# A change to a kernel

A Trainium2 kernel in Tile for eight cores. Each change is traced through the code before it is run; then its result is given, and at the end why.

## The inputs

From the reference program:

~~~python
kernel_name = 'mk_seq_preln_d1_jaxref_r8_eccf03'
~~~

The reference program's inputs, by name, type and shape, before any split over the cores:

~~~text
L0_attn_hidden_states: bfloat16 [1, 1024, 512]
L0_attn_qkv_w: bfloat16 [12288, 512]
L0_attn_out_w: bfloat16 [512, 4096]
L0_attn_gate_w: bfloat16 [4096, 512]
L0_attn_norm_w: bfloat16 [4096]
L0_ffn_W_gate: bfloat16 [512, 8]
L0_ffn_b_gate: bfloat16 [8]
L0_ffn_W_e: bfloat16 [8, 512, 512]
L0_ffn_b_e: bfloat16 [8, 512]
~~~

## The kernel

This version passes the check below.

~~~python
import numpy as np
import ml_dtypes
from concourse import mybir
import concourse.bass as bass
F32 = mybir.dt.float32
BF16 = mybir.dt.bfloat16
F16 = mybir.dt.float16
ACT = mybir.ActivationFunctionType
OP = mybir.AluOpType
ENG = mybir.EngineType
GROUPS = [list(range(8))]
AX = ("core_a", "core_b", "hbm")
H = 4
C = 128
NCH = 8
EPS = 1e-5
PF = 528
def input_shard_spec():
    return {
        "L0_attn_qkv_w": (AX, None),
        "L0_attn_out_w": (None, AX),
        "L0_attn_gate_w": (AX, None),
        "L0_attn_norm_w": (AX,),
    }
def _tables():
    heads = 32
    base = 1.0 / 2.0 ** (8.0 / heads)
    factor = 1.0 - 1 / (32 - 1 + 1e-05) + 1e-05
    slope = (base ** (np.arange(heads) + 1.0)) * factor
    i = np.arange(C)
    diff = i[None, :] - i[:, None]
    mask = np.where(diff[None] >= 0, np.exp(-slope[:, None, None] * np.maximum(diff, 0)[None]), 0.0)
    kdec = np.exp(-slope[:, None] * (C - 1 - i)[None])
    qdec = np.exp(-slope[:, None] * (i + 1)[None])
    bd = np.exp(-slope * C)
    tab = np.zeros((8, 128, H * C + 8), np.float32)
    qd = np.zeros((8, 128, H * C), np.float32)
    for r in range(8):
        hs = slice(r * H, r * H + H)
        tab[r, :, : H * C] = mask[hs].transpose(1, 0, 2).reshape(128, H * C)
        tab[r, :, H * C : H * C + H] = kdec[hs].T
        tab[r, :, H * C + H :] = bd[hs][None]
        qd[r] = qdec[hs].reshape(1, H * C)
    p = np.arange(128)
    selr = np.zeros((128, 2, 2, 16), np.float32)
    for c in range(2):
        selr[:, c, c, :] = p[:, None] % 16 == np.arange(16)[None]
    selr = selr.reshape(128, 2, 32)
    same = (p[:, None] % 32 == np.arange(32)[None]).astype(np.float32)
    cb = np.concatenate(
        [np.eye(128, dtype=np.float32), selr.reshape(128, 64), np.tile(selr, (1, 1, 4)).reshape(128, 256), same], 1)
    avg = 0.25 * (p[:, None] % 32 == p[None] % 32)
    m8 = 0.5 * (np.arange(8)[None] % 4 == (p // 32)[:, None])
    cf = np.concatenate([avg, m8, -avg], 1).astype(np.float32)
    return tab, qd.astype(ml_dtypes.bfloat16), cb.astype(ml_dtypes.bfloat16), cf
def kernel(tc, ins, outs):
    nc = tc.nc
    x = ins["L0_attn_hidden_states"]
    qkv_w, out_w = ins["L0_attn_qkv_w"], ins["L0_attn_out_w"]
    gate_w, norm_w = ins["L0_attn_gate_w"], ins["L0_attn_norm_w"]
    w_gate, b_gate = ins["L0_ffn_W_gate"], ins["L0_ffn_b_gate"]
    w_e, b_e = ins["L0_ffn_W_e"], ins["L0_ffn_b_e"]
    out = outs[0]
    tab_np, qd_np, cb_np, cf_np = _tables()
    tab_d = nc.inline_tensor(tab_np, name="dectab")
    qd_d = nc.inline_tensor(qd_np, name="qdectab")
    cb_d = nc.inline_tensor(cb_np, name="cbtab")
    cf_d = nc.inline_tensor(cf_np, name="cftab")
    with (
        tc.sbuf_pool(name="const", bufs=1) as cp,
        tc.sbuf_pool(name="work", bufs=2) as wp,
        tc.psum_pool(name="pp", bufs=2) as pp,
        tc.psum_pool(name="pa", bufs=1) as pa,
    ):
        cb = cp.tile([128, 480], BF16, name="cb")
        ident = cb[:, 0:128]
        selr = cb[:, 128:192].rearrange("p (c m) -> p c m", c=2)
        selr4 = cb[:, 192:448].rearrange("p (c m) -> p c m", c=2)
        same = cb[:, 448:480]
        cf = cp.tile([128, 264], F32, name="cf")
        avg, m8, navg = cf[:, 0:128], cf[:, 128:136], cf[:, 136:264]
        id16 = cp.tile([128, 128], F16, name="id16")
        xr = x[0].rearrange("(q c p) d -> q p c d", p=128, c=2)
        xt = [cp.tile([128, 2, 512], BF16, name=f"xt{q}") for q in range(4)]
        wn = [cp.tile([128, H, 512], BF16, name=f"wn{t}") for t in range(4)]
        own = cp.tile([128, 4, 512], BF16, name="own")
        qkv_r = qkv_w[:, :].rearrange("(h t d) k -> t d h k", t=3, d=128)
        nc.scalar.dma_start(out=cb[:, 0:128], in_=cb_d[:, 0:128])
        nc.sync.dma_start(out=xt[0][:, 0, :], in_=xr[0][:, 0, :])
        nc.sync.dma_start(out=wn[1][:, 0:2, :], in_=qkv_r[1][:, 0:2, :])
        nc.sync.dma_start(out=wn[1][:, 2:4, :], in_=qkv_r[1][:, 2:4, :])
        nc.scalar.dma_start(out=xt[0][:, 1, :], in_=xr[0][:, 1, :])
        nc.sync.dma_start(out=wn[0][:, 0:2, :], in_=qkv_r[0][:, 0:2, :])
        nc.sync.dma_start(out=wn[0][:, 2:4, :], in_=qkv_r[0][:, 2:4, :])
        nc.sync.dma_start(out=wn[2][:], in_=qkv_r[2])
        nc.sync.dma_start(out=wn[3][:], in_=gate_w[:, :].rearrange("(h d) k -> d h k", d=128))
        nc.sync.dma_start(out=xt[1][:], in_=xr[1])
        pid = nc.sync.partition_id()
        tab = cp.tile([128, H * C + 8], F32, name="tab")
        nc.sync.dma_start(out=tab[:], in_=tab_d[bass.ds(pid, 1), :, :].rearrange("r p f -> (r p) f"))
        nw = cp.tile([128, H], BF16, name="nw")
        with nc.allow_non_contiguous_dma(reason="512 norm weights"):
            nc.sync.dma_start(out=nw[:], in_=norm_w[:].rearrange("(h d) -> d h", d=128))
        nc.sync.dma_start(out=own[:], in_=out_w[:, :].rearrange("(b n) e -> n b e", n=128))
        qdt = cp.tile([128, H * C], BF16, name="qdt")
        nc.sync.dma_start(out=qdt[:], in_=qd_d[bass.ds(pid, 1), :, :].rearrange("r p f -> (r p) f"))
        for q in (2, 3):
            nc.sync.dma_start(out=xt[q][:], in_=xr[q])
        nc.sync.dma_start(out=cf[:], in_=cf_d[:, :])
        nc.sync.dma_start(out=cb[:, 128:480], in_=cb_d[:, 128:480])
        wg = cp.tile([128, 4, 8], BF16, name="wg")
        with nc.allow_non_contiguous_dma(reason="router weights"):
            nc.sync.dma_start(out=wg[:], in_=w_gate[:, :].rearrange("(k p) e -> p k e", p=128))
        bg = cp.tile([1, 8], BF16, name="bg")
        nc.sync.dma_start(out=bg[:], in_=b_gate[:].rearrange("(o e) -> o e", o=1))
        be = cp.tile([1, 8 * 512], BF16, name="be")
        nc.sync.dma_start(out=be[:], in_=b_e[:, :].rearrange("(o e) h -> o (e h)", o=1))
        xown = cp.tile([128, 4, 128], BF16, name="xown")
        xo = x[0].rearrange("(q c s t) (j f) -> s c j t q f", q=4, c=2, s=8, t=16, j=4)
        for j in range(4):
            for c in range(2):
                nc.sync.dma_start(
                    out=xown[j * 32 + c * 16 : j * 32 + c * 16 + 16, :, :],
                    in_=xo[bass.ds(pid, 1), c, j, :, :, :].rearrange("s t q f -> (s t) q f"),
                )
        we = []
        for e in range(8):
            t = cp.tile([128, 4, 512], BF16, name=f"we{e}")
            nc.sync.dma_start(out=t[:], in_=w_e[e].rearrange("(k p) h -> p k h", p=128))
            we.append(t)
        ones = cp.tile([128, 512], BF16, name="ones")
        nc.vector.memset(ones[:], 1.0)
        mhalf = cp.tile([128, 1], F32, name="mhalf")
        nc.vector.memset(mhalf[:], -0.5)
        eps2 = cp.tile([128, 2], F32, name="eps2")
        nc.vector.memset(eps2[:, 0:1], 0.0)
        nc.vector.memset(eps2[:, 1:2], EPS)
        nc.vector.tensor_copy(id16[:], ident)
        warm = cp.tile([128, 8], F32, name="warm")
        nc.scalar.activation(warm[:], ones[:, 0:8], ACT.Silu)
        wT = [cp.tile([128, 4, 512], BF16, name=f"wT{t}") for t in range(4)]
        owT = cp.tile([128, H, 512], F16, name="owT")
        xnT = [cp.tile([128, 4, 256], F16, name=f"xnT{q}") for q in range(4)]
        qT, kT, gt, vv = {}, {}, {}, {}
        part = [cp.tile([128, 2, PF], BF16, name=f"part{q}") for q in range(4)]
        recv = [cp.tile([128, 2, PF], BF16, name=f"recv{q}") for q in range(4)]
        gath = [cp.tile([32, 8, 512], BF16, name=f"gath{q}") for q in range(4)]
        for q in range(4):
            nc.gpsimd.memset(part[q][:, :, 512:PF], 0.0)
        nws = cp.tile([128, H], F32, name="nws")
        flip = [0]
        def evac(dst, src):
            flip[0] ^= 1
            if flip[0]:
                nc.vector.tensor_copy(dst, src)
            else:
                nc.scalar.copy(dst, src)
        def pow_rsqrt(dst):
            nc.gpsimd.tensor_tensor(dst, dst, mhalf[:], OP.pow)
        lnt = {}
        def keep_warm(n):
            ps = pa.tile([128, 512], F32, name="po")
            for _ in range(n):
                nc.tensor.matmul(ps[:], lhsT=ones[:, 0:128], rhs=ones[:], start=True, stop=True)
        def ln_a(q, c):
            st = wp.tile([128, 6], F32, name="st")
            mv = wp.tile([128, 2], F32, name=f"mv{c}")
            rs = wp.tile([128, 1], F32, name=f"rs{c}")
            nc.vector.bn_stats(st[:], xt[q][:, c, :])
            nc.vector.bn_aggr(mv[:], st[:])
            nc.vector.tensor_scalar(rs[:], mv[:, 1:2], EPS, None, OP.add)
            pow_rsqrt(rs[:])
            lnt[q, c] = mv, rs
        def ln_b(q, c):
            mv, rs = lnt[q, c]
            xn = wp.tile([128, 512], F16, name=f"xn{c}")
            nc.vector.tensor_scalar(xn[:], xt[q][:, c, :], mv[:, 0:1], rs[:], OP.subtract, OP.mult)
            lnt[q, c] = xn
        def tr_x(q, c, pool=pp, tag="proj"):
            ps = pool.tile([128, 4, 128], F16, name=tag)
            for k in range(4):
                nc.tensor.transpose(ps[:, k, :], lnt[q, c][:, k * 128 : (k + 1) * 128], id16[:])
            nc.vector.tensor_copy(xnT[q][:, :, c * 128 : (c + 1) * 128], ps[:])
        def tr_w(t, i, pool, tag, eng):
            ps = pool.tile([128, 4, 256], BF16, name=tag)
            for h in range(2):
                for k in range(4):
                    nc.tensor.transpose(
                        ps[:, k, h * 128 : (h + 1) * 128],
                        wn[t][:, 2 * i + h, k * 128 : (k + 1) * 128], ident)
            dst = wT[t][:, :, i * 256 : (i + 1) * 256]
            if eng:
                nc.scalar.copy(dst, ps[:])
            else:
                nc.vector.tensor_copy(dst, ps[:])
        def tr_o(h0):
            ps = pp.tile([128, 2, 512], BF16, name="proj")
            for h in range(2):
                for b in range(4):
                    nc.tensor.transpose(
                        ps[:, h, b * 128 : (b + 1) * 128],
                        own[:, b, (h0 + h) * 128 : (h0 + h + 1) * 128], ident)
            for h in range(2):
                nc.vector.tensor_scalar(owT[:, h0 + h, :], ps[:, h, :], nws[:, h0 + h : h0 + h + 1], None, OP.mult)
        def proj_t(q, t, i):
            ps = pp.tile([128, 2, 256], F32, name="proj")
            for h in range(2):
                for k in range(4):
                    nc.tensor.matmul(
                        ps[:, h, :], lhsT=wT[t][:, k, (2 * i + h) * 128 : (2 * i + h + 1) * 128],
                        rhs=xnT[q][:, k, :], start=(k == 0), stop=(k == 3))
            if t == 3:
                if i == 0:
                    gt[q] = wp.tile([128, H, 256], F32, name="gt")
                nc.scalar.activation(gt[q][:, 2 * i : 2 * i + 2, :], ps[:], ACT.Tanh, scale=0.5)
            else:
                d = (qT, kT)[t]
                if i == 0:
                    d[q] = wp.tile([128, H, 256], BF16, name=f"qk{t}")
                nc.scalar.activation(d[q][:, 2 * i : 2 * i + 2, :], ps[:], ACT.Silu)
        def proj_v(q, c):
            ps = pp.tile([128, 512], F32, name="proj")
            for k in range(4):
                nc.tensor.matmul(ps[:], lhsT=xnT[q][:, k, c * 128 : (c + 1) * 128],
                                 rhs=wT[2][:, k, :], start=(k == 0), stop=(k == 3))
            vv[q, c] = wp.tile([128, 512], BF16, name=f"vv{c}")
            nc.scalar.activation(vv[q, c][:], ps[:], ACT.Silu)
        kvs = {}
        T = {}
        mask = tab[:, 0 : H * C]
        def s1(c):
            q, o = c // 2, (c % 2) * 128
            sc = pa.tile([128, H, 128], F32, name="sc")
            for h in range(H):
                nc.tensor.matmul(sc[:, h, :], lhsT=kT[q][:, h, o : o + 128], rhs=qT[q][:, h, o : o + 128],
                                 start=True, stop=True)
            scT = wp.tile([128, H, 128], BF16, name="scT")
            nc.vector.tensor_tensor(scT[:].rearrange("p h i -> p (h i)"), sc[:].rearrange("p h i -> p (h i)"), mask, OP.mult)
            T["sc", c] = scT
            if c > 0:
                qd = wp.tile([128, H, 128], BF16, name="qd")
                nc.gpsimd.tensor_tensor(qd[:], qT[q][:, :, o : o + 128], qdt[:].rearrange("p (h i) -> p h i", h=H), OP.mult)
                T["qd", c] = qd
            if c < NCH - 1:
                kt = pa.tile([128, H, 128], BF16, name="kt")
                for h in range(H):
                    nc.tensor.transpose(kt[:, h, :], kT[q][:, h, o : o + 128], ident)
                kd = wp.tile([128, H, 128], BF16, name="kd")
                for h in range(H):
                    nc.scalar.mul(kd[:, h, :], kt[:, h, :], tab[:, H * C + h : H * C + h + 1])
                T["kd", c] = kd
        def s2(c):
            if c == NCH - 1:
                return
            v, kd = vv[c // 2, c % 2], T["kd", c]
            pk = pa.tile([128, H, 128], F32, name="pk")
            for h in range(H):
                nc.tensor.matmul(pk[:, h, :], lhsT=kd[:, h, :], rhs=v[:, h * 128 : (h + 1) * 128], start=True, stop=True)
            new = wp.tile([128, H, 128], BF16, name="kv", bufs=3)
            if c == 0:
                nc.vector.tensor_copy(new[:], pk[:])
            else:
                nc.vector.tensor_tensor(new[:], pk[:], T["od", c][:], OP.add)
            kvs[c + 1] = new
            if c + 1 < NCH - 1:
                od = wp.tile([128, H, 128], F32, name="od")
                nc.gpsimd.tensor_tensor(
                    od[:], new[:], tab[:, H * C + H : H * C + 2 * H].unsqueeze(2).to_broadcast([128, H, 128]), OP.mult)
                T["od", c + 1] = od
        def s3(c):
            q, o = c // 2, (c % 2) * 128
            v, scT, old = vv[q, c % 2], T["sc", c], kvs.get(c)
            at = pa.tile([128, H, 128], F32, name="at")
            for h in range(H):
                nc.tensor.matmul(at[:, h, :], lhsT=v[:, h * 128 : (h + 1) * 128], rhs=scT[:, h, :],
                                 start=True, stop=(old is None))
                if old is not None:
                    nc.tensor.matmul(at[:, h, :], lhsT=old[:, h, :], rhs=T["qd", c][:, h, :], start=False, stop=True)
            sq = wp.tile([128, H, 128], BF16, name="sq")
            nc.scalar.activation(sq[:], at[:], ACT.Square)
            g = wp.tile([128, H, 128], BF16, name="g")
            nc.vector.scalar_tensor_tensor(g[:], gt[q][:, :, o : o + 128], 1.0, at[:], OP.add, OP.mult)
            T["g", c], T["sq", c] = g, sq
        def s4(c):
            q = c // 2
            g, sq = T["g", c], T["sq", c]
            po = pa.tile([128, 512], F32, name="po")
            for h in range(H):
                nc.tensor.matmul(po[:], lhsT=g[:, h, :], rhs=owT[:, h, :], start=(h == 0), stop=(h == H - 1))
            ss = pa.tile([128, 1], F32, name="sm")
            for h in range(H):
                nc.tensor.matmul(ss[:], lhsT=sq[:, h, :], rhs=ones[:, 0:1], start=(h == 0), stop=(h == H - 1))
            p = part[q]
            nc.scalar.copy(p[:, c % 2, 0:512], po[:])
            nc.vector.tensor_copy(p[:, c % 2, 512:513], ss[:])
            nc.vector.tensor_tensor(p[:, c % 2, 513:514], ss[:], p[:, c % 2, 512:513], OP.subtract)
        def send(q):
            inc = cc.remote_dma_broadcast_einops(
                recv[q][:], part[q][:], remote_sem=cc.sems[q], rearrange="R (S t) c f -> S (R t) c f",
                sizes={"t": 16})
            cc.wait_inc(cc.sems[q], inc, acquire=[recv[q][:]])
        def m1a(q):
            r = recv[q]
            m1p = pa.tile([128, 132], F32, name="sm")
            o2, s2p = m1p[:, 0:128], m1p[:, 128:129]
            for c in range(2):
                for i in range(2):
                    nc.tensor.matmul(s2p, lhsT=selr4[:, c, :], rhs=r[:, c, 512 + i : 513 + i],
                                     start=(c + i == 0), stop=(c + i == 2))
            for c in range(2):
                for j in range(4):
                    nc.tensor.matmul(o2[32 * j : 32 * j + 32, :], lhsT=selr[:, c, :], rhs=r[:, c, j * 128 : (j + 1) * 128],
                                     start=(c == 0), stop=(c == 1), tile_position=(0, 32 * j))
            sv = wp.tile([128, 1], F32, name="sv")
            nc.vector.tensor_scalar(sv[:], s2p, 4096.0 * EPS, None, OP.add)
            pow_rsqrt(sv[:])
            T["o2", q], T["sv", q] = o2, sv
        def m1b(q):
            y = wp.tile([128, 128], F32, name="y")
            nc.vector.scalar_tensor_tensor(y[:], T["o2", q], T["sv", q][:], xown[:, q, :], OP.mult, OP.add)
            st = wp.tile([128, 6], F32, name="st2")
            nc.vector.bn_stats(st[:], y[:])
            mq = wp.tile([128, 2], F32, name="mq")
            nc.vector.bn_aggr(mq[:], st[:])
            nc.vector.scalar_tensor_tensor(mq[:, 1:2], mq[:, 0:1], mq[:, 0:1], mq[:, 1:2], OP.mult, OP.add)
            T["y", q], T["mq", q] = y, mq
        def m2a(q):
            mp = pa.tile([128, 4], F32, name="sm")
            nc.tensor.matmul(mp[:, 0:2], lhsT=avg, rhs=T["mq", q][:], start=True, stop=True)
            nc.tensor.matmul(mp[:, 2:3], lhsT=navg, rhs=T["mq", q][:, 0:1], start=True, stop=True)
            ms = wp.tile([128, 2], F32, name="ms")
            nc.vector.tensor_tensor(ms[:], mp[:, 0:2], eps2[:], OP.add)
            vr = wp.tile([128, 1], F32, name="vr")
            nc.vector.scalar_tensor_tensor(vr[:], mp[:, 2:3], ms[:, 0:1], ms[:, 1:2], OP.mult, OP.add)
            pow_rsqrt(vr[:])
            T["ms", q], T["vr", q] = ms, vr
        def m2b(q):
            yn = wp.tile([128, 128], F16, name="yn")
            nc.vector.tensor_scalar(yn[:], T["y", q][:], T["ms", q][:, 0:1], T["vr", q][:], OP.subtract, OP.mult)
            T["yn", q] = yn
        def m3(q):
            pt = pa.tile([128, 128], F16, name="kt")
            nc.tensor.transpose(pt[:], T["yn", q][:], id16[:])
            ynT = wp.tile([128, 4, 32], F16, name="ynT")
            nc.vector.tensor_copy(ynT[:].rearrange("p j t -> p (j t)"), pt[:])
            T["ynT", q] = ynT
        def m4z(q, g):
            z = pp.tile([128, 512], F32, name="proj")
            for i in range(4):
                e = 4 * g + i
                nc.tensor.matmul(z[32 * i : 32 * i + 32, :], lhsT=ones[0:1, 0:32], rhs=be[:, e * 512 : (e + 1) * 512],
                                 start=True, stop=False, tile_position=(0, 32 * i))
            T["z", q, g] = z
        def m4(q, g):
            ynT, z = T["ynT", q], T["z", q, g]
            for k in range(4):
                for i in range(4):
                    nc.tensor.matmul(z[32 * i : 32 * i + 32, :], lhsT=ynT[:, k, :], rhs=we[4 * g + i][:, k, :],
                                     start=False, stop=(k == 3), tile_position=(0, 32 * i))
            r = wp.tile([128, 512], BF16, name=f"r{g}")
            nc.scalar.activation(r[:], z[:], ACT.Relu)
            T["r", q, g] = r
        def m5(q):
            lg = pa.tile([128, 8], F32, name="sm")
            ynT = T["ynT", q]
            for i in range(4):
                nc.tensor.matmul(lg[32 * i : 32 * i + 32, :], lhsT=ones[0:1, 0:32], rhs=bg[:], start=True, stop=False,
                                 tile_position=(0, 32 * i))
            for k in range(4):
                for i in range(4):
                    nc.tensor.matmul(lg[32 * i : 32 * i + 32, :], lhsT=ynT[:, k, :], rhs=wg[:, k, :],
                                     start=False, stop=(k == 3), tile_position=(0, 32 * i))
            top = wp.tile([128, 8], F32, name="top")
            nc.vector.max(top[:], lg[:])
            ew = wp.tile([128, 8], F32, name="ew")
            nc.vector.scalar_tensor_tensor(ew[:], lg[:], top[:, 1:2], m8, OP.is_ge, OP.mult)
            w2 = wp.tile([128, 2], F32, name="w2")
            nc.vector.reduce_sum(w2[:], ew[:].rearrange("p (g e) -> p g e", g=2), axis=mybir.AxisListType.X)
            selw = wp.tile([128, 2, 32], BF16, name="selw")
            for g in range(2):
                nc.vector.tensor_scalar(selw[:, g, :], same, w2[:, g : g + 1], None, OP.mult)
            T["selw", q] = selw
        def m6(q):
            selw = T["selw", q]
            mo = pa.tile([128, 128], F32, name="po")
            for g in range(2):
                for j in range(4):
                    nc.tensor.matmul(mo[32 * j : 32 * j + 32, :], lhsT=selw[:, g, :], rhs=T["r", q, g][:, j * 128 : (j + 1) * 128],
                                     start=(g == 0), stop=(g == 1), tile_position=(0, 32 * j))
            yo = wp.tile([128, 128], BF16, name="yo")
            nc.vector.tensor_tensor(yo[:], mo[:], T["y", q][:], OP.add)
            inc = cc.remote_dma_broadcast_einops(
                gath[q][:], yo[:], remote_sem=cc.sems[4 + q], repeat="R (j p) f -> S p R (j f)", sizes={"p": 32})
            cc.wait_inc(cc.sems[4 + q], inc, acquire=[gath[q][:]])
            o_r = out[0].rearrange("(q c r t) d -> q c t r d", q=4, c=2, r=8)
            for c in range(2):
                (nc.sync, nc.scalar)[c].dma_start(out=o_r[q, c], in_=gath[q][c * 16 : (c + 1) * 16, :, :])
        def m4f(q):
            m4z(q, 0)
            m4(q, 0)
            m4z(q, 1)
            m4(q, 1)
        with (
            tc.collective(replica_groups=GROUPS, shared_outs=[t[:] for t in recv + gath], sems=8) as cc,
            tc.manual_schedule(engines={ENG.PE, ENG.Activation, ENG.DVE}),
        ):
            keep_warm(6)
            ln_a(0, 0)
            ln_a(0, 1)
            tr_w(1, 0, pp, "proj", 1)
            ln_b(0, 0)
            tr_w(1, 1, pp, "proj", 1)
            tr_x(0, 0, pa, "kt")
            ln_b(0, 1)
            tr_w(0, 0, pa, "sc", 1)
            tr_x(0, 1, pa, "at")
            proj_t(0, 1, 0)
            tr_w(0, 1, pa, "pk", 0)
            proj_t(0, 1, 1)
            tr_w(2, 0, pa, "sc", 0)
            proj_t(0, 0, 0)
            tr_w(2, 1, pa, "pk", 0)
            proj_t(0, 0, 1)
            nc.vector.tensor_scalar(nws[:], nw[:], 0.5 * 64.0, None, OP.mult)
            tr_w(3, 0, pa, "at", 0)
            proj_v(0, 0)
            tr_w(3, 1, pa, "po", 0)
            ln_a(1, 0)
            ln_a(1, 1)
            for q in range(4):
                a, b, n, p = 2 * q, 2 * q + 1, q + 1, q - 1
                s1(a)
                if q == 0:
                    tr_o(0)
                if q < 3:
                    proj_v(q, 1)
                s2(a)
                s1(b)
                if q == 2:
                    m6(0)
                if q < 3:
                    ln_b(n, 0)
                    ln_b(n, 1)
                if q > 0:
                    m1a(p)
                proj_t(q, 3, 0)
                if q == 0:
                    tr_o(2)
                proj_t(q, 3, 1)
                if q < 3:
                    tr_x(n, 0)
                    tr_x(n, 1)
                s2(b)
                if q > 0:
                    m1b(p)
                s3(a)
                if q < 3:
                    proj_t(n, 1, 0)
                else:
                    proj_v(q, 1)
                if q > 0:
                    m2a(p)
                s3(b)
                s4(a)
                if q > 0:
                    m2b(p)
                if q < 3:
                    proj_t(n, 1, 1)
                s4(b)
                send(q)
                if q > 0:
                    m3(p)
                if q < 2:
                    ln_a(q + 2, 0)
                    ln_a(q + 2, 1)
                if q < 3:
                    proj_t(n, 0, 0)
                    proj_t(n, 0, 1)
                    proj_v(n, 0)
                if q == 1:
                    m4f(0)
                    m5(0)
            m4f(1)
            m5(1)
            m1a(3)
            m4z(2, 0)
            m4(2, 0)
            m6(1)
            m1b(3)
            m4z(2, 1)
            m4(2, 1)
            m2a(3)
            m5(2)
            m4z(3, 0)
            m4z(3, 1)
            m2b(3)
            m6(2)
            m3(3)
            m4(3, 0)
            m5(3)
            m4(3, 1)
            m6(3)
~~~

## The check

Each version is built for the chip and then run in the instruction-level simulator with its race detector on. The run must end, and the outputs must be finite and agree with the reference within bounds. A version can fail by a data race, a semaphore race, a deadlock, NaN or inf, wrong values, a read of memory that it has not written, or a refusal by the build. The simulator fills memory that was never written with NaN and refuses most reads of bytes that still belong to an earlier tile. Tile gives a tile its slot at its first write; tiles of one tag take their slots in the order in which the code first writes them, while other ready work may be reordered; a deadlock over slots is found when the kernel is built.

## Change 1, to the kernel above

~~~diff
--- before.py
+++ after.py
@@ -51,7 +51,7 @@
         [np.eye(128, dtype=np.float32), selr.reshape(128, 64), np.tile(selr, (1, 1, 4)).reshape(128, 256), same], 1)
     avg = 0.25 * (p[:, None] % 32 == p[None] % 32)
     m8 = 0.5 * (np.arange(8)[None] % 4 == (p // 32)[:, None])
-    cf = np.concatenate([avg, m8, -avg], 1).astype(np.float32)
+    cf = np.concatenate([avg, m8], 1).astype(np.float32)
     return tab, qd.astype(ml_dtypes.bfloat16), cb.astype(ml_dtypes.bfloat16), cf
 def kernel(tc, ins, outs):
     nc = tc.nc
@@ -77,8 +77,8 @@
         selr = cb[:, 128:192].rearrange("p (c m) -> p c m", c=2)
         selr4 = cb[:, 192:448].rearrange("p (c m) -> p c m", c=2)
         same = cb[:, 448:480]
-        cf = cp.tile([128, 264], F32, name="cf")
-        avg, m8, navg = cf[:, 0:128], cf[:, 128:136], cf[:, 136:264]
+        cf = cp.tile([128, 136], F32, name="cf")
+        avg, m8 = cf[:, 0:128], cf[:, 128:136]
         id16 = cp.tile([128, 128], F16, name="id16")
         xr = x[0].rearrange("(q c p) d -> q p c d", p=128, c=2)
         xt = [cp.tile([128, 2, 512], BF16, name=f"xt{q}") for q in range(4)]
@@ -201,7 +201,7 @@
                         ps[:, h, b * 128 : (b + 1) * 128],
                         own[:, b, (h0 + h) * 128 : (h0 + h + 1) * 128], ident)
             for h in range(2):
-                nc.vector.tensor_scalar(owT[:, h0 + h, :], ps[:, h, :], nws[:, h0 + h : h0 + h + 1], None, OP.mult)
+                nc.scalar.mul(owT[:, h0 + h, :], ps[:, h, :], nws[:, h0 + h : h0 + h + 1])
         def proj_t(q, t, i):
             ps = pp.tile([128, 2, 256], F32, name="proj")
             for h in range(2):
@@ -276,15 +276,15 @@
                                  start=True, stop=(old is None))
                 if old is not None:
                     nc.tensor.matmul(at[:, h, :], lhsT=old[:, h, :], rhs=T["qd", c][:, h, :], start=False, stop=True)
+            g = wp.tile([128, H, 128], BF16, name="g")
+            nc.vector.scalar_tensor_tensor(g[:], gt[q][:, :, o : o + 128], 1.0, at[:], OP.add, OP.mult)
             sq = wp.tile([128, H, 128], BF16, name="sq")
             nc.scalar.activation(sq[:], at[:], ACT.Square)
-            g = wp.tile([128, H, 128], BF16, name="g")
-            nc.vector.scalar_tensor_tensor(g[:], gt[q][:, :, o : o + 128], 1.0, at[:], OP.add, OP.mult)
             T["g", c], T["sq", c] = g, sq
-        def s4(c):
+        def s4(c, tag="po"):
             q = c // 2
             g, sq = T["g", c], T["sq", c]
-            po = pa.tile([128, 512], F32, name="po")
+            po = pa.tile([128, 512], F32, name=tag)
             for h in range(H):
                 nc.tensor.matmul(po[:], lhsT=g[:, h, :], rhs=owT[:, h, :], start=(h == 0), stop=(h == H - 1))
             ss = pa.tile([128, 1], F32, name="sm")
@@ -316,7 +316,7 @@
             pow_rsqrt(sv[:])
             T["o2", q], T["sv", q] = o2, sv
         def m1b(q):
-            y = wp.tile([128, 128], F32, name="y")
+            y = wp.tile([128, 128], F32, name="y", bufs=3)
             nc.vector.scalar_tensor_tensor(y[:], T["o2", q], T["sv", q][:], xown[:, q, :], OP.mult, OP.add)
             st = wp.tile([128, 6], F32, name="st2")
             nc.vector.bn_stats(st[:], y[:])
@@ -327,11 +327,10 @@
         def m2a(q):
             mp = pa.tile([128, 4], F32, name="sm")
             nc.tensor.matmul(mp[:, 0:2], lhsT=avg, rhs=T["mq", q][:], start=True, stop=True)
-            nc.tensor.matmul(mp[:, 2:3], lhsT=navg, rhs=T["mq", q][:, 0:1], start=True, stop=True)
             ms = wp.tile([128, 2], F32, name="ms")
             nc.vector.tensor_tensor(ms[:], mp[:, 0:2], eps2[:], OP.add)
             vr = wp.tile([128, 1], F32, name="vr")
-            nc.vector.scalar_tensor_tensor(vr[:], mp[:, 2:3], ms[:, 0:1], ms[:, 1:2], OP.mult, OP.add)
+            nc.vector.scalar_tensor_tensor(vr[:], ms[:, 0:1], ms[:, 0:1], ms[:, 1:2], OP.mult, OP.subtract, reverse1=True)
             pow_rsqrt(vr[:])
             T["ms", q], T["vr", q] = ms, vr
         def m2b(q):
@@ -351,12 +350,14 @@
                 nc.tensor.matmul(z[32 * i : 32 * i + 32, :], lhsT=ones[0:1, 0:32], rhs=be[:, e * 512 : (e + 1) * 512],
                                  start=True, stop=False, tile_position=(0, 32 * i))
             T["z", q, g] = z
-        def m4(q, g):
+        def m4(q, g, ks=(0, 1, 2, 3)):
             ynT, z = T["ynT", q], T["z", q, g]
-            for k in range(4):
+            for k in ks:
                 for i in range(4):
                     nc.tensor.matmul(z[32 * i : 32 * i + 32, :], lhsT=ynT[:, k, :], rhs=we[4 * g + i][:, k, :],
                                      start=False, stop=(k == 3), tile_position=(0, 32 * i))
+            if 3 not in ks:
+                return
             r = wp.tile([128, 512], BF16, name=f"r{g}")
             nc.scalar.activation(r[:], z[:], ACT.Relu)
             T["r", q, g] = r
@@ -409,13 +410,13 @@
             ln_a(0, 1)
             tr_w(1, 0, pp, "proj", 1)
             ln_b(0, 0)
+            ln_b(0, 1)
+            tr_x(0, 0, pa, "kt")
             tr_w(1, 1, pp, "proj", 1)
-            tr_x(0, 0, pa, "kt")
-            ln_b(0, 1)
-            tr_w(0, 0, pa, "sc", 1)
             tr_x(0, 1, pa, "at")
+            tr_w(0, 0, pa, "sc", 0)
             proj_t(0, 1, 0)
-            tr_w(0, 1, pa, "pk", 0)
+            tr_w(0, 1, pa, "pk", 1)
             proj_t(0, 1, 1)
             tr_w(2, 0, pa, "sc", 0)
             proj_t(0, 0, 0)
@@ -425,15 +426,17 @@
             tr_w(3, 0, pa, "at", 0)
             proj_v(0, 0)
             tr_w(3, 1, pa, "po", 0)
-            ln_a(1, 0)
-            ln_a(1, 1)
             for q in range(4):
                 a, b, n, p = 2 * q, 2 * q + 1, q + 1, q - 1
                 s1(a)
                 if q == 0:
                     tr_o(0)
+                    ln_a(1, 0)
+                    ln_a(1, 1)
                 if q < 3:
                     proj_v(q, 1)
+                else:
+                    proj_t(q, 3, 0)
                 s2(a)
                 s1(b)
                 if q == 2:
@@ -441,32 +444,35 @@
                 if q < 3:
                     ln_b(n, 0)
                     ln_b(n, 1)
+                    proj_t(q, 3, 0)
                 if q > 0:
                     m1a(p)
-                proj_t(q, 3, 0)
                 if q == 0:
                     tr_o(2)
                 proj_t(q, 3, 1)
                 if q < 3:
-                    tr_x(n, 0)
-                    tr_x(n, 1)
+                    tr_x(n, 0, pa, "kt")
+                    tr_x(n, 1, pa, "po")
                 s2(b)
+                s3(a)
                 if q > 0:
                     m1b(p)
-                s3(a)
                 if q < 3:
                     proj_t(n, 1, 0)
                 else:
                     proj_v(q, 1)
+                s4(a)
+                s3(b)
                 if q > 0:
                     m2a(p)
-                s3(b)
-                s4(a)
+                if q < 3:
+                    proj_t(n, 1, 1)
+                else:
+                    m4z(1, 0)
+                    m4(1, 0)
                 if q > 0:
                     m2b(p)
-                if q < 3:
-                    proj_t(n, 1, 1)
-                s4(b)
+                s4(b, "po" if q < 3 else "pk")
                 send(q)
                 if q > 0:
                     m3(p)
@@ -479,22 +485,25 @@
                     proj_v(n, 0)
                 if q == 1:
                     m4f(0)
-                    m5(0)
-            m4f(1)
-            m5(1)
+                if q in (1, 2):
+                    m5(p)
+            m4z(1, 1)
+            m4(1, 1)
+            m4z(2, 0)
+            m4(2, 0, (0, 1))
             m1a(3)
-            m4z(2, 0)
-            m4(2, 0)
-            m6(1)
+            m4(2, 0, (2, 3))
             m1b(3)
             m4z(2, 1)
             m4(2, 1)
+            m6(1)
             m2a(3)
             m5(2)
+            m2b(3)
             m4z(3, 0)
             m4z(3, 1)
-            m2b(3)
             m6(2)
+            keep_warm(1)
             m3(3)
             m4(3, 0)
             m5(3)
~~~

### Trace

1. Hunks in order.
 - `cf` shrinks from 264 to 136 columns and `navg` goes.
 - `tr_o` evacuates with `nc.scalar.mul` instead of DVE.
 - `s3` issues `g` before `sq`; `s4` takes a PSUM tag.
 - `y` gets `bufs=3`.
 - `m2a` drops the second matmul and computes `vr` from `ms` with `reverse1=True`.
 - `m4` takes a subset `ks`.
 - Prologue: `tr_x`, `ln_b` and `tr_w` are reordered, and two evacuation engines swap.
 - Loop: `ln_a(1,*)`, `proj_t(q,3,0)`, `m1b`, `s4(a)`, `m2a`, `proj_t(n,1,1)` move; `tr_x` goes to tags `kt` and `po`; `m4z(1,0)`, `m4(1,0)` enter trip 3; `s4(7)` uses `pk`; `m5(1)` enters trip 2.
 - Tail: `m4(2,0)` is split around `m1a(3)`, `m6(1)` and `m2b(3)` move, and `keep_warm(1)` is added.

2. `cf`. The host array is avg 128 + m8 8 = 136 columns, and the tile is [128,136]. Slices 0:128 and 128:136 fit; `cf_d[:, :]` matches. Is `navg` still read? Its sole reader was the removed matmul. Closed.

3. `m2a`. The old value was (-mean)*ms0 + ms1. The new one is ms0*ms0, then `OP.subtract` with operands reversed: ms1 - ms0². As ms1 is E[y²]+EPS and ms0 is the mean plus 0.0, both equal variance plus EPS. Without the reversal the pow would receive a negative number and give NaN, but the flag is there. All operands are fp32 SBUF slices of one tile, starting at partition 0, so the quadrant hazard of two Vector inputs does not arise. `mp[:, 2:4]` is now unwritten; is it read? `mp[:, 0:2]` is the only read. Whether the builder takes `reverse1` on this instruction is not shown by another use; a small residual risk.

4. `tr_o`. `nc.scalar.mul(owT[...], ps[:, h, :], nws[...])` reads bf16 PSUM, writes fp16 SBUF, and scales by a [128,1] fp32 pointer. The Trainium skill's PSUM page lets ScalarE read any dtype at element alignment. `nws` is written by DVE before the loop, ahead of `tr_o(0)`. Legal, and the values equal the former product.

5. `s3`. `g` and `sq` both read `at`, on DVE and ACT. Can they collide in one bank? The PSUM page makes even read against read a collision, but Tile orders same-bank accesses of two engines within a tensor, whichever is coded first. Neither `sq` nor `g` reads the other, and Tile's order between them follows the code, so the swap cannot cycle.

6. Prologue. `ln_b(0,0)`, `ln_b(0,1)` precede `tr_x(0,0)` and `tr_x(0,1)`; tags `xn0`, `xn1` differ. `proj_t(0,1,0)` needs `wT[1]` columns 0:256 from `tr_w(1,0)` and both halves of `xnT[0]`: all are coded before. `sc` holds `tr_w(0,0)`, evacuated by DVE, then `tr_w(2,0)`. `pk` holds `tr_w(0,1)`, evacuated by ACT, then `tr_w(2,1)`. Every tile is drained inside its own helper.

7. `ln_a(1,*)` now follows `tr_o(0)` in trip 0, and `ln_b(1,*)` comes after `s1(1)`. So `lnt[1,c]` exists in time. For later trips, `ln_a(q+2)` at the end of trips 0 and 1 still serves trips 1 and 2.

8. Slots of `sm` (one buffer), the place where a held tile could stop the queue. Trip 1: `m1a(0)` allocates, and `o2` is read last by `m1b(0)`, now after `s3(2)`. What allocates `sm` between them? `proj_t`, `tr_x`, `s2`, `s3` use `proj`, `kt`, `po`, `pk`, `at`. Next comes `s4(2)`, after `m1b(0)`. Then `m2a(0)`, `s4(3)`, `m5(0)` each drain before the next. Tail: `m1a(3)`, two steps of `m4`, `m1b(3)`, then `m2a(3)`, `m5(2)`. No overlap.

9. `po`. Trip 2: `m6(0)` `mo`, drained by `yo`; `tr_x(3,1)`, drained by DVE; `s4(4)` drained by ACT; `s4(5)`. Trip 3 has `s4(6)` on `po`, and `s4(7)` on `pk`, whose last tenant `s2(6)` was read by the `new` add; `s2(7)` returns first. `kt`: `s1(b)` is drained by four `scalar.mul`, then `tr_x(n,0)`, then `m3`. The PSUM count stays two `proj` plus six single tags, eight banks. Each new tile is at most 2 KiB.

10. `s4(a)` before `s3(b)`: `g` and `sq` of chunk a are consumed, then `at` is refilled after both readers. `s3(b)` uses `kvs[b]` written by `s2(a)`. `kv` with three slots holds a, a+1, a+2 when `s2(b)` writes, while `s3(a)` still needs a. Fits.

11. Trip 3. `proj_t(3,3,0)` moves up: `gt[3]` takes `gt[1]`'s slot, last read in trip 1; `xnT[3]` was filled in trip 2. `proj_v(3,1)` is needed first by `s3(7)`, coded later. `s2(7)` returns before touching `vv`. `proj_t(n,1,1)` still precedes trip n's `s1`.

12. `m4(1,0)` in trip 3 needs `ynT(1)`: `m3(1)` ran in trip 2. `m5(1)` in trip 2 comes after that `m3(1)`. `ynT` has two slots: `m3(2)` takes slot of 0, whose readers `m4f(0)`, `m5(0)` are in trip 1; `m3(3)` takes slot of 1, after `m4(1,1)`. `selw`: `m5(2)` replaces 0 (used by `m6(0)` in trip 2), `m5(3)` replaces 1 (used by `m6(1)` earlier).

13. `m6(1)` now follows `m4(2,1)`. Does `r0(2)` or `r1(2)` overwrite what `m6(1)` needs? With two slots they replace `r0(0)`, `r1(0)`, read by `m6(0)`. `r0(3)` replaces `r0(1)` after `m6(1)`. `y`: at `m1b(3)`, y(1) and y(2) are still unread by `m6`, so three slots are needed; `bufs=3` lets y(3) take y(0). With two this would have been a slot deadlock. `mq`, `ms`, `vr`, `yn` of 3 replace those of 1, finished in trip 2. SBUF: y adds 512 bytes per partition, `cf` gives back 512.

14. Split `m4(2,0)`. `m4z` starts each 32-row group, `ks=(0,1)` accumulates and returns before the Relu, and `(2,3)` finishes with stop at k=3. Does `m1a(3)`'s start clear bits in `z`? The PSUM page limits the clear to the output's own 2 KiB bank, and `m1a` writes `sm`, a different bank. `proj`: z(1,1) is drained, z(2,0) opened; z(2,1) takes z(1,1)'s slot after `m1b(3)`; z(3,0), z(3,1) follow drained ones.

15. `keep_warm(1)` takes `po` after `m6(2)`'s add and starts fresh. It has no reader, so it releases at its matmul; `m6(3)` follows.

16. Remote semaphores: `cc.sems[q]` and `cc.sems[4+q]` keep one use each. `send(3)` is still issued before `m1a(3)` on every core, so no core waits on an arrival that its peers place behind that same wait. `part`, `recv`, `gath` are per q.

17. No fault was found. The riskiest access is y(3)'s slot while `m6(1)` is pending, closed by `name="y", bufs=3`; next is `reverse1` at build. The forecast is a pass.

Verdict before the run: it passes the check (chance of passing: 90 in 100).

### Result

The version passed the check.

## Why change 1 passed

A near version deadlocked:

~~~text
concourse.bass_interp.DeadlockException: Deadlock detected!
Tile y_1478 (needed by I-1479, InstTensorScalarPtr from kernel.py::320) is waiting for a slot of tag 'y' (without tag= or offset=, a tile's tag is its name) of pool 'work' (bufs=2); all of that tag's slots are held by y_1100, y_1325.
If the tiles on a line above must be live at the same time, raise bufs= for their tag or give some of them another tag.
Core 0, ins I-1481, InstBNStats from kernel.py::322 deadlocked waiting for instruction I-1479, InstTensorScalarPtr from kernel.py::320 to complete in instruction I-1481
[cut]
~~~

From that version to this one:

~~~diff
--- before.py
+++ after.py
@@ -317,5 +317,5 @@
             T["o2", q], T["sv", q] = o2, sv
         def m1b(q):
-            y = wp.tile([128, 128], F32, name="y")
+            y = wp.tile([128, 128], F32, name="y", bufs=3)
             nc.vector.scalar_tensor_tensor(y[:], T["o2", q], T["sv", q][:], xown[:, q, :], OP.mult, OP.add)
             st = wp.tile([128, 6], F32, name="st2")
~~~

The easiest place to break is `m1b(3)`. The change moves `m6(1)` from before `m1b(3)` to after `m4(2, 1)`, so `y` of q=1 is still unread when `y` of q=3 is first written. `y` of q=2 is also live, because `m6(2)` comes later still.

Each `y` is kept for its `m6`, where `nc.vector.tensor_tensor(yo[:], mo[:], T["y", q][:], OP.add)` reads it. Three must therefore exist at once, and `y = wp.tile([128, 128], F32, name="y", bufs=3)` leaves q=3 a free slot, because `m6(0)` had already released the tile of q=0 in trip 2.

The near version differs only in lacking `bufs=3`. Its message says y_1478 waits for a slot of tag 'y' (bufs=2) held by y_1100 and y_1325. By the code these are likely the tiles of q=3, q=1 and q=2. DVE is in the list of `tc.manual_schedule`, so the add that would free q=1, coded after the write that waits, stays behind it. The bn_stats I-1481 then waits on I-1479.

The rule comes from the message and the code: a tag needs as many slots as it has tiles live together. In the earlier kernel `m6(1)` stood before `m1b(3)`, so two slots sufficed there.

On a chip. No chip run of this version is shown, and a pass in the simulator leaves that open.

The trace in hindsight. Step 13 decided it: it counted `y` of q=1 and q=2 as unread at `m1b(3)`, gave q=3 the slot of q=0, and said that two slots "would have been a slot deadlock", which the near version's run confirms. Its recounts hold: `y` grows by 128 × 4 = 512 bytes per partition and `cf` shrinks by 512; the banks in step 9 are two `proj` plus `sc`, `kt`, `pk`, `at`, `po`, `sm`, eight in all. The pass settles step 3's doubt whether the builder takes `reverse1=True` there, for the build and simulator only.

To carry over. When a tile's last reader, such as `m6(1)`, is moved behind a later write of the same tag on a manually scheduled engine, count the tiles of that tag that are live at that write and compare the count with `bufs`.
